# A change to a kernel

A Trainium2 kernel in raw Bass. Each change is traced through the code before it is run; then its result is given, and at the end why.

## The inputs

The reference program's inputs, by name, type and shape:

~~~text
dense_ctx: float32 [2048, 16]
ids: int32 [2048, 40]
tbl_0: float32 [125000, 64]
tbl_1: float32 [1000, 64]
tbl_2: float32 [12500, 64]
tbl_3: float32 [1000, 64]
tbl_4: float32 [125000, 64]
tbl_5: float32 [1250, 64]
tbl_6: float32 [125000, 64]
tbl_7: float32 [1250, 64]
tbl_8: float32 [1000, 64]
tbl_9: float32 [1000, 64]
tbl_10: float32 [1000, 64]
tbl_11: float32 [1000, 64]
tbl_12: float32 [1000, 64]
tbl_13: float32 [1000, 64]
tbl_14: float32 [1000, 64]
tbl_15: float32 [1250, 64]
tbl_16: float32 [1250, 64]
tbl_17: float32 [12500, 64]
tbl_18: float32 [1000, 64]
tbl_19: float32 [1000, 64]
tbl_20: float32 [1250, 64]
tbl_21: float32 [1000, 64]
tbl_22: float32 [1000, 64]
tbl_23: float32 [1250, 64]
tbl_24: float32 [12500, 64]
tbl_25: float32 [12500, 64]
tbl_26: float32 [12500, 64]
tbl_27: float32 [1250, 64]
tbl_28: float32 [1000, 64]
tbl_29: float32 [1000, 64]
tbl_30: float32 [12500, 64]
tbl_31: float32 [1250, 64]
tbl_32: float32 [12500, 64]
tbl_33: float32 [1250, 64]
tbl_34: float32 [1250, 64]
tbl_35: float32 [1250, 64]
tbl_36: float32 [1250, 64]
tbl_37: float32 [1250, 64]
tbl_38: float32 [1250, 64]
tbl_39: float32 [1250, 64]
W_top1: float32 [796, 512]
b_top1: float32 [512]
W_top2: float32 [512, 256]
b_top2: float32 [256]
W_top3: float32 [256, 1]
L0_rec_W: float32 [780, 64, 64]
~~~

## The kernel

This version passes the check below.

~~~python
import concourse.bass as bass
from concourse import mybir
from contextlib import ExitStack
BATCH, FIELDS, DIM = 2048, 40, 64
PAIRS = FIELDS * (FIELDS - 1) // 2
DENSE, H1, H2 = 16, 512, 256
VOCAB = [125000, 1000, 12500, 1000, 125000, 1250, 125000, 1250, 1000, 1000, 1000, 1000, 1000, 1000, 1000,
         1250, 1250, 12500, 1000, 1000, 1250, 1000, 1000, 1250, 12500, 12500, 12500, 1250, 1000, 1000,
         12500, 1250, 12500, 1250, 1250, 1250, 1250, 1250, 1250, 1250]
P = 128
CB = 512
CHUNKS = BATCH // CB
SUB = CB // P
T = FIELDS // 2
ROW_F = 8
ROW_I = P // ROW_F
ROW_T = T - ROW_F // 2
def step_list(blocks, rows):
    steps, visits = [], []
    for lo, hi in blocks:
        ks = [2 * i + h for j in range(T // 4) for i in (j, T // 2 - 1 - j) for h in (0, 1)] if hi == T else range(hi)
        for k in ks:
            first, v = len(steps), len(visits)
            if k % 2 and k > lo:
                steps.append(("half", v, k - 1, None))
                visits[-1][2] = first
            by_row = rows and 2 * k + 1 < ROW_I
            full = [("full", v, k, t) for t in range(max(lo, k + 1), ROW_T if by_row else hi)]
            if by_row:
                apart = (len(full) - 2) // 4
                for h in (0, 1):
                    if len(steps) % 2:
                        steps.append(full.pop(0))
                    for a in (0, 1):
                        steps += [("row", v, k, (h, a))] + full[:apart]
                        full = full[apart:]
            steps += full
            visits.append([k, first, len(steps) - 1])
    return steps, visits
N = T * T // 2
ZSTEPS = 32
Z_ORDER = [0, 1, 2, 3, 6, 4, 5]
ZG = len(Z_ORDER)
ZTWO = 2
DENSE_BLOCK, DENSE_ROW = 5, 96
LASTK = DENSE_ROW + DENSE
WS = 5
WSLOTS = N // WS
WRING = 4
RAWRING = 3
WCOLS = 2 * P
HALF = WS * WCOLS // 2
SPLIT_BEFORE = [4, 7, 10, 12, 14]
XRING = 4
GRING = 4
PRING = 4
UBUF = 3
TSTEPS = T // 2
STAGE_LAG = 2
LAG = 2
M1, M2 = H1 // P, H2 // P
TOP_GROUPS = M1 + M2 + 1
W12_AT = [10, 17, 22, 26]
TOP_AT = list(range(2, 80, 5)) + list(range(80, 146, 3))
def pair(i, j):
    return i * FIELDS - i * (i + 1) // 2 + (j - i - 1)
TOPS = ([(1, m, q, q == Z_ORDER[-1]) for m in range(M1) for q in Z_ORDER] +
        [(2, m, q, q == M1 - 1) for m in range(M2) for q in range(M1)] +
        [(3, 0, q, q == M2 - 1) for q in range(M2)])
class Plan:
    def __init__(self, first, prefetch):
        self.first = first
        self.steps, self.visits = (step_list([(0, 4), (4, 8), (8, 12), (12, T)], False) if first else
                                   step_list([(0, T)], True))
        self.columns = [n for n, s in enumerate(self.steps) if s[0] != "row"]
        self.rows = [n for n, s in enumerate(self.steps) if s[0] == "row"]
        self.batches = len(self.columns) // 2
        self.groups = -(-len(self.columns) // ZSTEPS)
        self.places = []
        pair_at = None
        for n, s in enumerate(self.steps):
            if s[0] == "row" and s[3][1] == 0:
                pair_at = [n, n + 1]
                self.places.append(pair_at)
            elif s[0] == "row":
                self.places.append(pair_at)
                pair_at = None
            else:
                self.places.append([n + 1] if pair_at else [n])
        self.free_after = [max(n for n in range(N) if set(self.places[n]) & set(range(x * WS, x * WS + WS)))
                           for x in range(WSLOTS)]
        assert self.groups == (ZG if first else ZG - 1) and len(self.columns) % PRING == 0
        assert len(self.steps) == N and len(self.visits) % XRING == 0
        out = []
        tops = [] if first else list(TOPS)
        own = 0
        staged = 0 if first else 2
        split = loaded = 0
        later = []
        own_at = {21: 4, 30: 5, 43: 6, 53: 7, 63: 8, 72: 9}
        ahead = [86 + 11 * i if first else 24 + 17 * i for i in range(TSTEPS)]
        queue = [(t, e) for t in range(GRING) for e in (0, 1)] if prefetch else []
        summed = 0
        def take_later(n):
            while later and later[0][0] <= n:
                out.append(later.pop(0)[1])
        def need(t):
            nonlocal own, split, loaded
            while first and own <= t // 2:
                while own < len(SPLIT_BEFORE) and split < SPLIT_BEFORE[own]:
                    out.extend([("split", split), ("split low", split)])
                    split += 1
                    if loaded < WRING:
                        out.append(("load", loaded))
                        loaded += 1
                out.append(("transpose", 0, own))
                own += 1
        for n, (kind, v, k, t) in enumerate(self.steps):
            need(k + 1 if kind == "half" else t)
            if n in own_at:
                need(2 * own_at[n])
            take_later(n)
            more = True
            while staged <= v or more and staged < len(self.visits) and (
                    staged < XRING or self.visits[staged - XRING][2] < n) and (
                    not first or self.visits[staged][0] // 2 < own):
                more = False
                out.append(("stage", 0, staged))
                room = self.visits[staged][1] - n
                low = n + (min(STAGE_LAG, room // 3) if first else 0)
                later.append((low, ("low", 0, staged)))
                later.append((low + (min(2, room // 3) if first else min(8, room // 2)), ("spread", 0, staged)))
                staged += 1
            while later and staged > 0 and any(o[2] <= v for _, o in later if o[0] != "split low"):
                out.append(later.pop(0)[1])
            assert staged > v
            take_later(n)
            while first and split < WSLOTS and (split - 8) * WS <= n:
                out += [("split", split), ("split low", split)]
                split += 1
            while first and loaded < WSLOTS and (loaded - WRING + 1) * WS <= n:
                assert loaded < split
                out.append(("load", loaded))
                loaded += 1
            if n in TOP_AT and tops:
                out.append(("top", tops.pop(0)))
            out.append(("pairs", n))
            if prefetch and n in ahead:
                i = ahead.index(n)
                while queue and queue[0][0] <= 2 * i + 1:
                    out.append(("gather",) + queue.pop(0))
                out.append(("transpose", 1, i))
                queue += [(t, e) for t in (2 * i + GRING, 2 * i + GRING + 1) if t < T for e in (0, 1)]
            if queue and (not first and n % 4 == 0 or first and own == TSTEPS and (n % 3 == 0 or queue[0][0] < GRING)):
                out.append(("gather",) + queue.pop(0))
            if kind == "row":
                out.append(("reduce", n))
            if summed < self.batches and self.columns[2 * summed + 1] + LAG <= n:
                self.add_sum(out, summed)
                summed += 1
        assert staged == len(self.visits) and not later and not queue and not tops
        for j in range(summed, self.batches):
            self.add_sum(out, j)
        if prefetch:
            out += [("stage", 1, 0), ("low", 1, 0), ("stage", 1, 1), ("low", 1, 1), ("spread", 1, 0), ("spread", 1, 1)]
        out.append(("last z",))
        self.order = out
        uses = [o for o in out if o[0] in ("pairs", "transpose", "turn")]
        self.buffer = {o: i % UBUF for i, o in enumerate(uses)}
        self.before = {o: uses[i - UBUF] if i >= UBUF else None for i, o in enumerate(uses)}
    def add_sum(self, out, j):
        out.append(("sum", j))
        if self.rows and j + 1 == Z_ORDER.index(6) * ZSTEPS // 2:
            assert [o for o in out if o[0] == "reduce"][-1][1] == self.rows[-1]
            out.append(("turn",))
    def block(self, g):
        order = [q for q in Z_ORDER if q != 6 or not self.rows]
        return order[g]
    def z_place(self, m, h):
        g = m // ZSTEPS
        s = 2 * (m - g * ZSTEPS) + h
        ways = 3 if g == self.groups - 1 else 4
        return g, s % ways, s // ways
    def z_rows(self):
        out = []
        for m, n in enumerate(self.columns):
            kind, _, k, t = self.steps[n]
            for h in (0, 1):
                g, c, q = self.z_place(m, h)
                row = self.block(g) * P + 32 * c + 2 * q
                if kind == "half":
                    out.append((row + 1, pair(2 * (k + h), 2 * (k + h) + 1)))
                else:
                    out += [(row + e, pair(2 * k + h, 2 * t + e)) for e in (0, 1)]
        for n in self.rows:
            _, _, k, h = self.steps[n]
            i = 2 * k + h[0]
            out += [(6 * P + ROW_F * i + f, pair(i, FIELDS - ROW_F + f)) for f in range(ROW_F)]
        return out
FIRST, MIDDLE, LAST = Plan(True, True), Plan(False, True), Plan(False, False)
def slot_pieces():
    where = {(s[0],) + s[2:]: MIDDLE.places[i][0] for i, s in enumerate(MIDDLE.steps)}
    pieces = []
    for n, (kind, _, k, t) in enumerate(FIRST.steps):
        if (kind, k, t) in where:
            pieces.append((where[kind, k, t] * WCOLS, WCOLS, n * WCOLS))
        else:
            pieces += [(where["row", k, (h, 0)] * WCOLS + (t - ROW_T) * P, P, n * WCOLS + h * P) for h in (0, 1)]
    slots = [[] for _ in range(WSLOTS)]
    for at, size, source in sorted(pieces):
        slot, at = slots[at // (WS * WCOLS)], at % (WS * WCOLS)
        if slot and slot[-1][0] + slot[-1][1] == at and slot[-1][2] + slot[-1][1] == source:
            slot[-1] = (slot[-1][0], slot[-1][1] + size, slot[-1][2])
        else:
            slot.append((at, size, source))
    return slots
SLOT_PIECES = slot_pieces()
def loads_until(c, s):
    if isinstance(c, int) and c == 0:
        return s // WRING + 1
    return (WSLOTS // WRING + (c - 1) * sum(len(SLOT_PIECES[x]) for x in range(s % WRING, WSLOTS, WRING)) +
            sum(len(SLOT_PIECES[x]) for x in range(s % WRING, s + 1, WRING)))
def sums_before(c):
    if isinstance(c, int) and c == 0:
        return 0
    return FIRST.batches + (c - 1) * MIDDLE.batches
def visits_before(c):
    if isinstance(c, int) and c == 0:
        return 0
    return len(FIRST.visits) + (c - 1) * T
def pair_tower(nc, ids, tables, w_pairs, dense, w1, b1, w2, b2, w3, y):
    f32, f32r = mybir.dt.float32, mybir.dt.float32r
    i32, u32 = mybir.dt.int32, mybir.dt.uint32
    ALU = mybir.AluOpType
    ACT = mybir.ActivationFunctionType
    ctx = ExitStack()
    with ctx:
        def sb(name, shape, dt=f32):
            return ctx.enter_context(nc.sbuf_tensor(name, shape, dt))
        def sem(name):
            return ctx.enter_context(nc.semaphore(name))
        w_split = nc.dram_tensor("w_split", (P, N * WCOLS), f32, kind="Internal").ap()
        weights = sb("weights", [P, WRING, WS * WCOLS], f32r)
        staged = sb("staged", [P, XRING, 2, 2, CB], f32r)
        index_now = sb("index_now", [P, SUB * FIELDS], i32)
        gathered = sb("gathered", [P, GRING, SUB, 2 * DIM])
        emb = sb("emb", [P, 2 * T, CB])
        last_fields = sb("last_fields", [P, SUB, ROW_F * DIM])
        prod = sb("prod", [P, PRING, 2, CB])
        row_prod = sb("row_prod", [P, 2, ROW_F * DIM])
        row_sums = sb("row_sums", [P, SUB, P])
        z = sb("z", [P, ZG + ZTWO, CB])
        top_space = sb("top_space", [P, (M1 + 1) * CB + 2 * ZG * P])
        h1 = top_space[:, 0:M1 * CB].rearrange("p (m n) -> p m n", m=M1)
        ysb = top_space[0:1, M1 * CB:(M1 + 1) * CB]
        w12s = top_space[:, (M1 + 1) * CB:].rearrange("p (b q n) -> p b q n", b=2, q=ZG)
        raw = top_space[:, 0:RAWRING * HALF].rearrange("p (r n) -> p r n", r=RAWRING)
        high = top_space[:, RAWRING * HALF:2 * RAWRING * HALF].rearrange("p (r n) -> p r n", r=RAWRING)
        h2 = z[:, 3:3 + M2, :]
        w3s = sb("w3s", [P, M2])
        b1s = sb("b1s", [P, M1])
        b2s = sb("b2s", [P, M2])
        ident = sb("ident", [P, P])
        band = sb("band", [P, 62])
        u = ctx.enter_context(nc.psum_tensor("u", [P, UBUF, 2, CB], f32))
        zacc = ctx.enter_context(nc.psum_tensor("zacc", [P, CB], f32))
        tacc = ctx.enter_context(nc.psum_tensor("tacc", [P, CB], f32))
        index_loaded = sem("index_loaded")
        small_loaded = sem("small_loaded")
        w12_loaded = [sem(f"w12_loaded{i}") for i in (0, 1)]
        dense_loaded = sem("dense_loaded")
        ident_made = sem("ident_made")
        band_made = sem("band_made")
        raw_loaded = [sem(f"raw_loaded{i}") for i in range(RAWRING)]
        high_ready = sem("high_ready")
        split_ready = sem("split_ready")
        w_stored = [sem(f"w_stored{i}") for i in range(RAWRING)]
        w_loaded = [sem(f"w_loaded{i}") for i in range(WRING)]
        rows_gathered = [sem(f"rows_gathered{i}") for i in range(GRING)]
        rows_transposed = sem("rows_transposed")
        emb_ready = sem("emb_ready")
        last_kept = sem("last_kept")
        rows_reduced = sem("rows_reduced")
        rows_turned = sem("rows_turned")
        x_high = sem("x_high")
        x_low_first = sem("x_low_first")
        x_low_rest = sem("x_low_rest")
        staged_ready = sem("staged_ready")
        u_ready = sem("u_ready")
        prod_ready = sem("prod_ready")
        sums_done = sem("sums_done")
        z_copied = sem("z_copied")
        top_ready = sem("top_ready")
        top_copied = sem("top_copied")
        out_stored = sem("out_stored")
        block = ctx.enter_context(nc.Block())
        def emb_base(c, ahead):
            if isinstance(c, int):
                return (c + ahead) % 2 * T
            return (c - 1) * T if ahead else (2 - c) * T
        def z_block(c, ago, q):
            if q >= ZTWO:
                return z[:, q, :]
            if isinstance(c, int):
                return z[:, q + ZG * ((c - ago) % 2), :]
            place = (c - 1) * ZG + q if ago else (2 - c) * ZG + q
            return z[:, bass.ds(place, 1), :].rearrange("p o n -> p (o n)")
        def top_group(item):
            layer, m, _, _ = item
            return {1: 0, 2: M1, 3: M1 + M2}[layer] + m
        def last_accumulator(item):
            return (tacc[:, :], u[:, 0, 0, :], u[:, 0, 1, :])[top_group(item) % 3]
        def alone(engine, c):
            if not isinstance(c, int):
                engine.nop(nofuse=True)
        def chunks(engine, body):
            body(0, FIRST)
            with engine.Fori(1, CHUNKS - 1) as c:
                body(c, MIDDLE)
            body(CHUNKS - 1, LAST)
        def low_parts(engine, c, ahead, v, plan):
            k = MIDDLE.visits[v][0] if ahead else plan.visits[v][0]
            engine.wait_ge(x_high, visits_before(c + ahead) + v + 1)
            alone(engine, c)
            for e in (0, 1):
                own = slice(e * DIM, (e + 1) * DIM)
                x = emb[own, bass.ds(emb_base(c, ahead) + k, 1), :].rearrange("p o n -> p (o n)")
                ins = engine.tensor_tensor(staged[own, v % XRING, e, 1, :], x,
                                           staged[own, v % XRING, e, 0, :].bitcast(f32), ALU.subtract)
            ins.then_inc(x_low_first if plan is FIRST and not ahead else x_low_rest, 1)
        def split_low(engine, s):
            engine.wait_ge(high_ready, s + 1)
            engine.tensor_tensor(raw[:, s % RAWRING, :], raw[:, s % RAWRING, :], high[:, s % RAWRING, :],
                                 ALU.subtract).then_inc(split_ready, 1)
        @block.sync
        def _(sp):
            def load_raw(s):
                if s >= RAWRING:
                    sp.wait_ge(w_stored[s % RAWRING], (s // RAWRING) * 32)
                sp.dma_start(raw[:, s % RAWRING, :], w_pairs[:, s * HALF:(s + 1) * HALF]
                             ).then_inc(raw_loaded[s % RAWRING], 16)
            for s in range(RAWRING):
                load_raw(s)
            sp.dma_start(w3s[:, :], w3).then_inc(small_loaded, 16)
            sp.dma_start(b1s[:, :], b1).then_inc(small_loaded, 16)
            sp.dma_start(b2s[:, :], b2).then_inc(small_loaded, 16)
            for o in FIRST.order:
                if o[0] == "split low":
                    s = o[1]
                    sp.wait_ge(split_ready, s + 1)
                    for part, rows in ((high, slice(0, DIM)), (raw, slice(DIM, P))):
                        sp.dma_start(w_split[rows, s * 2 * HALF:(s + 1) * 2 * HALF].rearrange("p (h n) -> h p n", h=2),
                                     part[:, s % RAWRING, :]).then_inc(w_stored[s % RAWRING], 16)
                    if 1 <= s < WSLOTS - RAWRING + 1:
                        load_raw(s - 1 + RAWRING)
                elif o[0] == "load":
                    s = o[1]
                    sp.wait_ge(w_stored[s % RAWRING], (s // RAWRING + 1) * 32)
                    if s >= WRING:
                        sp.wait_ge(u_ready, (s - WRING + 1) * WS)
                    sp.dma_start(weights[:, s % WRING, :].bitcast(f32),
                                 w_split[:, s * WS * WCOLS:(s + 1) * WS * WCOLS]).then_inc(w_loaded[s % WRING], 16)
            def load_w12(image, b):
                if b < M1:
                    sp.dma_start(w12s[:, b % 2, :, :],
                                 w1[:, bass.ds(image, 1), b, :, :].rearrange("p o q n -> p (o q) n")
                                 ).then_inc(w12_loaded[b % 2], 16)
                else:
                    sp.dma_start(w12s[:, b % 2, 0:M1, :], w2[:, b - M1, :, :]).then_inc(w12_loaded[b % 2], 16)
            def body(c, plan):
                if plan is FIRST:
                    return
                image = 1 if plan is LAST else c - 1
                for s in range(WSLOTS):
                    if s < WRING:
                        sp.wait_ge(u_ready, (c - 1) * N + MIDDLE.free_after[s - WRING] + 1)
                    else:
                        sp.wait_ge(u_ready, c * N + plan.free_after[s - WRING] + 1)
                    if s < 2:
                        load_w12(image, s)
                    for at, size, source in SLOT_PIECES[s]:
                        sp.dma_start(weights[:, s % WRING, at:at + size].bitcast(f32),
                                     w_split[:, source:source + size]).then_inc(w_loaded[s % WRING], 16)
                    if s in W12_AT:
                        b = 2 + W12_AT.index(s)
                        sp.wait_ge(top_ready, (c - 1) * TOP_GROUPS + b - 1)
                        load_w12(image, b)
            chunks(sp, body)
            for b in range(M1 + M2):
                sp.wait_ge(top_ready, (CHUNKS - 1) * TOP_GROUPS + b - 1 if b > 1 else
                           (CHUNKS - 2) * TOP_GROUPS + M1 + M2 + b - 1)
                load_w12(1, b)
        @block.gpsimd
        def _(pool):
            pool.memset(ident[:, :], 0.0).then_inc(ident_made, 1)
            pool.wait_ge(ident_made, 1)
            pool.affine_select(out=ident[:, :], in_=ident[:, :], compare_op=ALU.not_equal, fill=1.0, base=0,
                               pattern=[[-1, P]], channel_multiplier=1).then_inc(ident_made, 1)
            def load_index(c):
                if not (isinstance(c, int) and c == 0):
                    for i in range(GRING):
                        pool.wait_ge(rows_gathered[i], c * (T // GRING * 2 * SUB * 16))
                alone(pool, c)
                pool.dma_start(index_now[:, :], ids[:, bass.ds(c * SUB * FIELDS, SUB * FIELDS)]
                               ).then_inc(index_loaded, 16)
                pool.wait_ge(index_loaded, (c + 1) * 16)
            def gather(c, t, e):
                if not (isinstance(c, int) and c == 0 and t < GRING):
                    pool.wait_ge(rows_transposed, c * TSTEPS + (t - GRING) // 2 + 1)
                    if t < GRING and not (isinstance(c, int) and c == 1):
                        pool.wait_ge(last_kept, 2 * (c - 1))
                pool.nop(nofuse=True)
                for s in range(SUB):
                    col = s * FIELDS + 2 * t + e
                    pool.indirect_dma_start(
                        out=gathered[:, t % GRING, s, e * DIM:(e + 1) * DIM], out_offset=None,
                        in_=tables[2 * t + e],
                        in_offset=bass.IndirectOffsetOnAxis(ap=index_now[:, col:col + 1].bitcast(u32), axis=0),
                    ).then_inc(rows_gathered[t % GRING], 16)
            load_index(0)
            for t in range(T):
                for e in (0, 1):
                    gather(0, t, e)
            def gathers_landed(c, t, e):
                for tt, halves in ((t, e + 1), (t - 1, 2)):
                    if tt >= 0:
                        pool.wait_ge(rows_gathered[tt % GRING],
                                     (c * (T // GRING) + tt // GRING) * (2 * SUB * 16) + halves * SUB * 16)
            def body(c, plan):
                gathered_last = (c, T - 1, 1)
                for o in plan.order:
                    if o[0] == "gather":
                        if o[1:] == (0, 0):
                            load_index(c + 1)
                        gather(c + 1, o[1], o[2])
                        gathered_last = (c + 1, o[1], o[2])
                    elif o[0] == "low" and not (plan is FIRST and o[1] == 0):
                        if gathered_last:
                            gathers_landed(*gathered_last)
                        low_parts(pool, c, o[1], o[2], plan)
                        pool.wait_ge(x_low_rest, (c + o[1] - 1) * T + o[2] + 1)
                        gathered_last = None
            chunks(pool, body)
        def slot_is_new(c, v):
            return isinstance(c, int) and c == 0 and v < XRING
        def staged_slot_free(engine, c, v, plan):
            if v >= XRING:
                engine.wait_ge(u_ready, c * N + plan.visits[v - XRING][2] + 1)
            elif not slot_is_new(c, v):
                engine.wait_ge(u_ready, (c - 1) * N + last_use(v) + 1)
        def last_use(v):
            return max(p.visits[len(p.visits) - XRING + v][2] for p in (FIRST, MIDDLE))
        @block.scalar
        def _(act):
            def copy_emb(c, ahead, i, plan):
                act.wait_ge(rows_transposed, (c + ahead) * TSTEPS + i + 1)
                if not (isinstance(c, int) and c + ahead < 2):
                    act.wait_ge(prod_ready, (c + ahead - 1) * N)
                alone(act, c)
                nc.scalar.activation(emb[:, bass.ds(emb_base(c, ahead) + 2 * i, 2), :],
                                     u[:, plan.buffer["transpose", ahead, i], :, :], ACT.Copy).then_inc(emb_ready, 1)
                if ahead and 2 * i >= ROW_T:
                    if not (isinstance(c, int) and c == 0):
                        act.wait_ge(prod_ready, c * N + plan.rows[-1] + 1)
                    for h in (0, 1):
                        t = 2 * i + h
                        ins = nc.scalar.activation(last_fields[:, :, (t - ROW_T) * P:(t - ROW_T + 1) * P],
                                                   gathered[:, t % GRING, :, :], ACT.Copy)
                    ins.then_inc(last_kept, 1)
            def stage(c, ahead, v, plan):
                k = MIDDLE.visits[v][0] if ahead else plan.visits[v][0]
                act.wait_ge(emb_ready, (c + ahead) * TSTEPS + k // 2 + 1)
                staged_slot_free(act, c + ahead, v, plan)
                alone(act, c)
                for e in (0, 1):
                    x = emb[e * DIM:(e + 1) * DIM, bass.ds(emb_base(c, ahead) + k, 1), :].rearrange("p o n -> p (o n)")
                    for half in (0, 1):
                        ins = nc.scalar.activation(staged[half * DIM:(half + 1) * DIM, v % XRING, e, 0, :], x,
                                                   ACT.Copy)
                ins.then_inc(x_high, 1)
            def spread(c, ahead, v):
                if isinstance(c, int) and c + ahead == 0:
                    act.wait_ge(x_low_first, v + 1)
                else:
                    act.wait_ge(x_low_rest, (c + ahead - 1) * T + v + 1)
                for e in (0, 1):
                    low = staged[:, v % XRING, e, 1, :]
                    ins = nc.scalar.activation(low[(1 - e) * DIM:(2 - e) * DIM, :],
                                               low[e * DIM:(e + 1) * DIM, :].bitcast(f32), ACT.Copy)
                ins.then_inc(staged_ready, 1)
            def split_high(s):
                act.wait_ge(raw_loaded[s % RAWRING], (s // RAWRING + 1) * 16)
                nc.scalar.activation(high[:, s % RAWRING, :].bitcast(f32r), raw[:, s % RAWRING, :], ACT.Copy
                                     ).then_inc(high_ready, 1)
            def copy_z(c, g, plan):
                act.wait_ge(sums_done, sums_before(c) + min((g + 1) * ZSTEPS // 2, plan.batches))
                if not (isinstance(c, int) and c == 0):
                    if g == ZTWO:
                        act.wait_ge(top_ready, (c - 1) * TOP_GROUPS + M1)
                    elif g == ZTWO + 1:
                        act.wait_ge(top_ready, c * TOP_GROUPS)
                    alone(act, c)
                q = plan.block(g)
                rows = DENSE_ROW if q == DENSE_BLOCK else P
                nc.scalar.activation(z_block(c, 0, q)[0:rows, :], zacc[0:rows, :], ACT.Copy).then_inc(z_copied, 1)
                if g == ZTWO:
                    act.dma_start(z[DENSE_ROW:LASTK, DENSE_BLOCK, :],
                                  dense[:, bass.ds(c * CB, CB)]).then_inc(dense_loaded, 16)
            def copy_top(c, item, tacc):
                layer, m, _, _ = item
                act.wait_ge(top_ready, c * TOP_GROUPS + top_group(item) + 1)
                if layer == 1:
                    ins = nc.scalar.activation(h1[:, m, :], tacc[:, :], ACT.Relu, bias=b1s[:, m:m + 1])
                elif layer == 2:
                    ins = nc.scalar.activation(h2[:, m, :], tacc[:, :], ACT.Relu, bias=b2s[:, m:m + 1])
                else:
                    ins = nc.scalar.activation(ysb, tacc[0:1, :], ACT.Copy)
                ins.then_inc(top_copied, 1)
                if layer == 3:
                    act.wait_ge(top_copied, (c + 1) * TOP_GROUPS)
                    act.dma_start(y[:, bass.ds(c * CB, CB)], ysb).then_inc(out_stored, 16)
                    act.wait_ge(out_stored, (c + 1) * 16)
            def body(c, plan):
                for o in plan.order:
                    if o[0] == "transpose":
                        copy_emb(c, o[1], o[2], plan)
                    elif o[0] == "stage":
                        stage(c, o[1], o[2], plan)
                    elif o[0] == "spread":
                        spread(c, o[1], o[2])
                    elif o[0] == "split":
                        split_high(o[1])
                    elif o[0] == "sum" and (o[1] + 1) * 2 % ZSTEPS == 0:
                        copy_z(c, (o[1] + 1) * 2 // ZSTEPS - 1, plan)
                    elif o[0] == "turn":
                        act.wait_ge(rows_turned, c)
                        nc.scalar.activation(z[:, 6, :], u[:, plan.buffer[o], 0, :], ACT.Copy).then_inc(z_copied, 1)
                    elif o[0] == "last z":
                        copy_z(c, plan.groups - 1, plan)
                    elif o[0] == "top" and o[1][3]:
                        copy_top(c - 1, o[1], tacc)
            act.wait_ge(small_loaded, 3 * 16)
            chunks(act, body)
            for item in TOPS:
                if item[3]:
                    copy_top(CHUNKS - 1, item, last_accumulator(item))
        @block.vector
        def _(dve):
            dve.memset(band[:, :], 0.0).then_inc(band_made, 1)
            dve.wait_ge(band_made, 1)
            dve.memset(band[0:DIM, 30:31], 1.0).then_inc(band_made, 1)
            dve.memset(band[DIM:P, 31:32], 1.0).then_inc(band_made, 1)
            def multiply(c, n, plan):
                kind, _, k, t = plan.steps[n]
                if plan is FIRST:
                    dve.wait_ge(emb_ready, (k + 1 if kind == "half" else t) // 2 + 1)
                elif n == 0:
                    dve.wait_ge(emb_ready, (c + 1) * TSTEPS)
                    dve.wait_ge(last_kept, 2 * c)
                dve.wait_ge(u_ready, c * N + n + 1)
                products = u[:, plan.buffer["pairs", n], :, :]
                if kind == "row":
                    j = plan.rows.index(n)
                    if j:
                        dve.wait_ge(rows_reduced, (c - 1) * 2 * ROW_I + j)
                    a = t[1]
                    nc.vector.tensor_tensor(row_prod[:, :, :], products, last_fields[:, 2 * a:2 * a + 2, :],
                                            ALU.mult).then_inc(prod_ready, 1)
                    return
                m = plan.columns.index(n)
                if not (isinstance(c, int) and c == 0 and m < PRING):
                    dve.wait_ge(sums_done, sums_before(c) + (m - PRING) // 2 + 1)
                alone(dve, c)
                if kind == "half":
                    x = emb[:, bass.ds(emb_base(c, 0) + k, 2), :]
                else:
                    x = emb[:, bass.ds(emb_base(c, 0) + t, 1), :].broadcast_to([P, 2, CB])
                nc.vector.tensor_tensor(prod[:, m % PRING, :, :], products, x, ALU.mult).then_inc(prod_ready, 1)
            def reduce_rows(c, n, plan):
                dve.wait_ge(prod_ready, c * N + n + 1)
                _, _, k, (h, a) = plan.steps[n]
                q = ROW_F * (2 * k + h)
                nc.vector.tensor_reduce(row_sums[:, 2 * a:2 * a + 2, q:q + ROW_F],
                                        row_prod[:, :, :].rearrange("p s (f e) -> p s f e", f=ROW_F),
                                        axis=mybir.AxisListType.X, op=ALU.add).then_inc(rows_reduced, 1)
            def body(c, plan):
                for o in plan.order:
                    if o[0] == "low" and plan is FIRST and o[1] == 0:
                        low_parts(dve, c, o[1], o[2], plan)
                    elif o[0] == "split low":
                        split_low(dve, o[1])
                    elif o[0] == "pairs":
                        multiply(c, o[1], plan)
                    elif o[0] == "reduce":
                        reduce_rows(c, o[1], plan)
            chunks(dve, body)
        @block.tensor
        def _(pe):
            def transpose_step(c, ahead, i, b):
                for h in (0, 1):
                    t = 2 * i + h
                    turns = (c + ahead) * (T // GRING) + t // GRING + 1
                    pe.wait_ge(rows_gathered[t % GRING], turns * (2 * SUB * 16))
                    for s in range(SUB):
                        last = nc.tensor.transpose(u[:, b, h, s * P:(s + 1) * P],
                                                   gathered[:, t % GRING, s, :], ident[:, :])
                last.then_inc(rows_transposed, 1)
            def pair_step(c, n, plan):
                kind, v, k, t = plan.steps[n]
                place = plan.places[n][0]
                for s in sorted({x // WS for x in plan.places[n]}):
                    if n and s <= max(x // WS for y in plan.places[:n] for x in y):
                        continue
                    pe.wait_ge(w_loaded[s % WRING], loads_until(c, s) * 16)
                if n == plan.visits[v][1] or n == 0:
                    pe.wait_ge(staged_ready, visits_before(c) + v + 1)
                w0 = place % (WRING * WS) * WCOLS
                w = weights[:, :, :].rearrange("p r n -> p (r n)")[:, w0:w0 + len(plan.places[n]) * WCOLS]
                out = u[:, plan.buffer["pairs", n], :, :]
                if kind == "row":
                    h, a = t
                    x = staged[:, v % XRING, h, :, :]
                    for b in (0, 1):
                        for part in (0, 1):
                            last = nc.tensor.matmul(out[:, b, :], x[:, part, (2 * a + b) * P:(2 * a + b + 1) * P], w,
                                                    start=(part == 0), stop=(part == 1))
                else:
                    for h in (0, 1):
                        x = staged[:, v % XRING, h, :, :] if kind == "full" else staged[:, (v - 1 + h) % XRING, 0, :, :]
                        for part in (0, 1):
                            last = nc.tensor.matmul(out[:, h, :], w[:, h * P:(h + 1) * P], x[:, part, :],
                                                    start=(part == 0), stop=(part == 1))
                last.then_inc(u_ready, 1)
            def sum_step(c, j, plan):
                pe.wait_ge(prod_ready, c * N + plan.columns[2 * j + 1] + 1)
                if j % (ZSTEPS // 2) == 0 and not (isinstance(c, int) and c == 0 and j == 0):
                    g = j // (ZSTEPS // 2)
                    pe.wait_ge(z_copied, c * ZG + (Z_ORDER.index(plan.block(g - 1)) + 1 if g else 0))
                tiles = [plan.z_place(m, h)[:2] for m in range(len(plan.columns)) for h in (0, 1)]
                for m in (2 * j, 2 * j + 1):
                    for h in (0, 1):
                        g, cg, q = plan.z_place(m, h)
                        last = nc.tensor.matmul(zacc[32 * cg:32 * cg + 32, :], band[:, 30 - 2 * q:62 - 2 * q],
                                                prod[:, m % PRING, h, :], start=(q == 0),
                                                stop=(g, cg) not in tiles[2 * m + h + 1:])
                last.then_inc(sums_done, 1)
            def turn_rows(c, b):
                pe.wait_ge(rows_reduced, c * 2 * ROW_I)
                for s in range(SUB):
                    last = nc.tensor.transpose(u[:, b, 0, s * P:(s + 1) * P], row_sums[:, s, :], ident[:, :])
                last.then_inc(rows_turned, 1)
            def top_step(now, ago, item, tacc):
                c = now - ago
                layer, m, q, end = item
                if q == 0:
                    group = top_group(item)
                    if ago:
                        if isinstance(c, int) and c > 0 or group:
                            pe.wait_ge(top_copied, c * TOP_GROUPS + group)
                    elif group == 0:
                        pe.wait_ge(top_copied, c * TOP_GROUPS)
                        pe.wait_ge(prod_ready, CHUNKS * N)
                    elif layer == 1:
                        if group == 3:
                            pe.wait_ge(top_copied, c * TOP_GROUPS + 1)
                    elif m == 0:
                        pe.wait_ge(top_copied, c * TOP_GROUPS + group)
                if layer < 3 and q == 0:
                    b = m if layer == 1 else M1 + m
                    pe.wait_ge(w12_loaded[b % 2], ((M1 + M2) // 2 * c + b // 2 + 1) * 16)
                if layer == 1 and m == 0:
                    pe.wait_ge(z_copied, c * ZG + Z_ORDER.index(q) + 1)
                    if q == DENSE_BLOCK:
                        pe.wait_ge(dense_loaded, (c + 1) * 16)
                if layer == 1:
                    rows = LASTK if q == DENSE_BLOCK else P
                    last = nc.tensor.matmul(tacc[:, :], w12s[0:rows, m % 2, q, :], z_block(now, ago, q)[0:rows, :],
                                            start=(q == 0), stop=end)
                elif layer == 2:
                    last = nc.tensor.matmul(tacc[:, :], w12s[:, (M1 + m) % 2, q, :], h1[:, q, :],
                                            start=(q == 0), stop=end)
                else:
                    last = nc.tensor.matmul(tacc[0:1, :], w3s[:, q:q + 1], h2[:, q, :], start=(q == 0), stop=end)
                if end:
                    last.then_inc(top_ready, 1)
            pe.wait_ge(ident_made, 2)
            pe.wait_ge(band_made, 3)
            pe.wait_ge(small_loaded, 3 * 16)
            def body(c, plan):
                begun = False
                for o in plan.order:
                    if o[0] in ("pairs", "transpose", "turn"):
                        if not begun and plan is not FIRST:
                            pe.wait_ge(emb_ready, (c + 1) * TSTEPS)
                            pe.wait_ge(prod_ready, c * N)
                            pe.wait_ge(z_copied, c * ZG - 1)
                        begun = True
                        if plan.before[o]:
                            if plan.before[o][0] == "pairs":
                                pe.wait_ge(prod_ready, c * N + plan.before[o][1] + 1)
                            elif plan.before[o][0] == "turn":
                                pe.wait_ge(z_copied, c * ZG + Z_ORDER.index(6) + 1)
                            else:
                                pe.wait_ge(emb_ready, (c + plan.before[o][1]) * TSTEPS + plan.before[o][2] + 1)
                    if o[0] == "pairs":
                        pair_step(c, o[1], plan)
                    elif o[0] == "transpose":
                        transpose_step(c, o[1], o[2], plan.buffer[o])
                    elif o[0] == "sum":
                        sum_step(c, o[1], plan)
                    elif o[0] == "turn":
                        turn_rows(c, plan.buffer[o])
                    elif o[0] == "top":
                        top_step(c, 1, o[1], tacc)
            chunks(pe, body)
            for item in TOPS:
                top_step(CHUNKS - 1, 0, item, last_accumulator(item))
def kernel(**inputs):
    import numpy as np
    import concourse.bacc as bacc
    from concourse.bass_utils import run_bass_kernel_spmd
    nc = bacc.Bacc("TRN2", target_bir_lowering=False, num_devices=1)
    arrays = {}
    def given(name, a):
        a = np.ascontiguousarray(a)
        arrays[name] = a
        return nc.dram_tensor(name, a.shape, mybir.dt.from_np(a.dtype), kind="ExternalInput").ap()
    ids = np.asarray(inputs["ids"])
    ids = given("ids", ids.reshape(CHUNKS * SUB, P, FIELDS).transpose(1, 0, 2).reshape(P, -1))
    tables = [given(f"tbl_{f}", np.asarray(inputs[f"tbl_{f}"])) for f in range(FIELDS)]
    w = np.asarray(inputs["L0_rec_W"])
    w_pairs = np.zeros((DIM, N, 2, P), w.dtype)
    for n, (kind, _, k, t) in enumerate(FIRST.steps):
        for h in (0, 1):
            if kind == "half":
                w_pairs[:, n, h, DIM:] = w[pair(2 * (k + h), 2 * (k + h) + 1)]
            else:
                for e in (0, 1):
                    w_pairs[:, n, h, e * DIM:(e + 1) * DIM] = w[pair(2 * k + h, 2 * t + e)]
    w_pairs = given("w_pairs", w_pairs.reshape(DIM, WSLOTS, 2, HALF).transpose(2, 0, 1, 3).reshape(P, -1))
    top1 = np.asarray(inputs["W_top1"])
    w1 = np.zeros((2, ZG * P, H1), top1.dtype)
    for image, plan in enumerate((FIRST, MIDDLE)):
        for row, p in plan.z_rows():
            w1[image, row] = top1[p]
        w1[image, DENSE_BLOCK * P + DENSE_ROW:DENSE_BLOCK * P + LASTK] = top1[PAIRS:]
    w1 = given("w_top1", w1.reshape(2, ZG, P, M1, P).transpose(2, 0, 3, 1, 4))
    w2 = given("w_top2", np.asarray(inputs["W_top2"]).reshape(M1, P, M2, P).transpose(1, 2, 0, 3))
    w3 = given("w_top3", np.asarray(inputs["W_top3"]).reshape(M2, P).T)
    b1 = given("b_top1", np.asarray(inputs["b_top1"]).reshape(M1, P).T)
    b2 = given("b_top2", np.asarray(inputs["b_top2"]).reshape(M2, P).T)
    dense = given("dense", np.asarray(inputs["dense_ctx"]).T)
    y = nc.dram_tensor("y", (BATCH, 1), mybir.dt.float32, kind="ExternalOutput").ap()
    pair_tower(nc, ids, tables, w_pairs, dense, w1, b1, w2, b2, w3, y.rearrange("b o -> o b"))
    r = run_bass_kernel_spmd(nc, [arrays], core_ids=[0])
    return r.results[0]["y"]
~~~

## The check

Each version is built for the chip and then run in the instruction-level simulator with its race detector on. The run must end, and the outputs must be finite and agree with the reference within bounds. A version can fail by a data race, a semaphore race, a deadlock, NaN or inf, wrong values, a read of memory that it has not written, or a refusal by the build. The simulator fills memory that was never written with NaN and refuses most reads of bytes that still belong to an earlier tile.

## Change 1, to the kernel above

~~~diff
--- before.py
+++ after.py
@@ -50,12 +50,13 @@
 RAWRING = 3
 WCOLS = 2 * P
 HALF = WS * WCOLS // 2
-SPLIT_BEFORE = [4, 7, 10, 12, 14]
+SPLIT_BEFORE = [4, 8, 12, 15, 17]
 XRING = 4
 GRING = 4
 PRING = 4
 UBUF = 3
 TSTEPS = T // 2
+SPLIT_LAG = 2
 STAGE_LAG = 2
 LAG = 2
 M1, M2 = H1 // P, H2 // P
@@ -97,8 +98,9 @@
         staged = 0 if first else 2
         split = loaded = 0
         later = []
+        half_split = []
         own_at = {21: 4, 30: 5, 43: 6, 53: 7, 63: 8, 72: 9}
-        ahead = [86 + 11 * i if first else 24 + 17 * i for i in range(TSTEPS)]
+        ahead = [82 + 12 * i if first else 24 + 17 * i for i in range(TSTEPS)]
         queue = [(t, e) for t in range(GRING) for e in (0, 1)] if prefetch else []
         summed = 0
         def take_later(n):
@@ -107,6 +109,8 @@
         def need(t):
             nonlocal own, split, loaded
             while first and own <= t // 2:
+                while half_split:
+                    out.append(half_split.pop(0)[1])
                 while own < len(SPLIT_BEFORE) and split < SPLIT_BEFORE[own]:
                     out.extend([("split", split), ("split low", split)])
                     split += 1
@@ -135,11 +139,14 @@
                 out.append(later.pop(0)[1])
             assert staged > v
             take_later(n)
-            while first and split < WSLOTS and (split - 8) * WS <= n:
-                out += [("split", split), ("split low", split)]
+            while first and split < WSLOTS and (split - 7) * WS <= n:
+                out.append(("split", split))
+                half_split.append((n + SPLIT_LAG, ("split low", split)))
                 split += 1
+            while half_split and half_split[0][0] <= n:
+                out.append(half_split.pop(0)[1])
             while first and loaded < WSLOTS and (loaded - WRING + 1) * WS <= n:
-                assert loaded < split
+                assert ("split low", loaded) in out
                 out.append(("load", loaded))
                 loaded += 1
             if n in TOP_AT and tops:
~~~

### Trace

1. The diff, hunk by hunk.
 - Constants: `SPLIT_BEFORE` becomes [4, 8, 12, 15, 17]; `SPLIT_LAG = 2` is new. This sets how many of the 40 weight splits precede the transposes `own` 0 to 4.
 - `half_split = []` is new, and `ahead` for FIRST becomes `82 + 12 * i`. This touches `gathered`, `u` and `emb`.
 - `need` drains `half_split` before its own splits.
 - The step loop emits "split" from `(split - 7) * WS <= n` and defers "split low" by two steps. This touches `raw`, `high`, `high_ready`, `split_ready`, `raw_loaded` and `w_stored`.
 - The assert now asks for `("split low", loaded) in out`.
 - No tile, shape or instruction changes. MIDDLE and LAST are guarded by `first`, so their orders stay as they were.

2. FIRST's steps. Block (0,4) gives 8 steps (n 0 to 7), (4,8) gives 24 (8 to 31), (8,12) gives 40 (32 to 71), and (12,20) gives 128 (72 to 199). Step 0 is full k=0, t=1; step 1 is k=0, t=2.

3. First trip, n=0. `need(1)` enters with own=0. It emits split and low 0 to 3 with loads 0 to 3, then transpose 0. Stage 0 follows with `room` = 0, so its low and spread also come out at n=0. The split loop then runs: (4-7)*5 = -15, -10, -5 and 0 are all <= 0, so splits 4, 5, 6 and 7 are emitted with their lows due at n=2. Then comes pairs 0.

4. Four splits are open against `RAWRING = 3`. Does ScalarE hang on one of them? `split_high(6)` waits on `raw_loaded[0]` for 48. Raw 6 is loaded by sync at low 4 (`load_raw(s - 1 + RAWRING)`), after `split_ready` 5. So ScalarE stands at split 6 until VectorE runs low 4. In VectorE's order, low 4 comes after pairs 0.

5. What pairs 0 needs: `emb_ready` 1 (transpose 0's copy, earlier on ScalarE) and `u_ready` 1. TensorE's step 0 needs `w_loaded[0]` 16 and `staged_ready` 1. Load 0 follows store 0 on sync. Spread 0 stands before split 4 on ScalarE. None of these lies behind split 6.

6. When does low 4 appear? At n=1, `need(2)` finds own=1 <= 1, and `out.append(half_split.pop(0)[1])` drains lows 4 to 7 ahead of transpose 1. VectorE's low 4 needs `high_ready` 5. Split 4 needs raw 4, loaded at low 2; split 5 needs raw 5, loaded at low 3. Both are available. Sync then stores 4, waits `w_stored[0]` >= 64 (stores 0 and 3) and loads raw 6; split 6 runs. Low 5 leads to raw 7, with `w_stored[1]` >= 64 from stores 1 and 4; split 7 runs. Lows 6 and 7 follow. The inversion resolves, and transpose 1 comes behind split 7 on ScalarE with nothing that splits 6 and 7 need waiting on it meanwhile.

7. Can split s overwrite `high` or `raw` while they are still being stored? ScalarE writes `high[s % 3]` only after raw s has landed, and sync issues that load only after `w_stored[s % 3]` reaches (s // 3) * 32, which counts both stores of s-3. VectorE rewrites `raw` in place only after `high_ready` s+1, by which time ScalarE's read is complete. Deferring the low widens only the interval between these two waits.

8. Order of the lows. `split_ready` and `high_ready` are counters, so lows must come in order of s. At n=5 split 8 is emitted, with its low at 7. At n=8 `need(4)` drains an empty list and emits pairs 9 to 11. At n=10 `need(6)` emits 12 to 14; at n=21 `own_at` gives 15 and 16. At n=50 split 17, low at 52; 18 at 55, low at 57. At n=72 low 21, split at 70, is drained by `need(18)`. The last is split 39 at n=160, low at 162. All 40 lows come out, ascending, and each `need` drains before it adds.

9. Middle waits. Split s at n=5(s-7) needs low s-2, emitted several steps earlier. Could sync block at a load before that low? Load s is emitted at n=5(s-3) and waits `u_ready` (s-3)*5, meaning steps 0 to n-1, all earlier in the order. No cycle arises.

10. Does the assert hold? Load 4 at n=5 has low 4 from n=1; load 7 at n=20 has low 7; load 17 at n=70 has low 17 from 52; load 39 at n=180 has low 39 from 162. The load waits `w_stored[s % 3]` at (s // 3 + 1) * 32, whose store precedes it on sync. Store s+3 cannot stand in for store s, because its raw load waited for s in full. The Trainium skill's DMA page warns about two in-flight transfers sharing one semaphore; here both DMAs of a store are awaited through the full 32.

11. `ahead`: positions 82, 94, ..., 190, all below 200. `own == TSTEPS` holds from n=72, so the eight first gathers go out at n=72 to 79, before transpose i=0 at 82. Gather t=0 of chunk 1 waits `rows_transposed` 10 - 2 + 1 = 9, which is chunk 0's pair 8, the last user of slot 0. Later ones are queued after transpose i, and any left are forced before transpose i+2. At n=166 t=18 and 19 are queued; they are out before 190, so `not queue` holds.

12. Is a PSUM buffer of `u` reused too early at the moved places? `buffer` and `before` are rebuilt from the final order, and TensorE waits `prod_ready` or `emb_ready` of the use three back. Transpose 9 at n=190 is copied on ScalarE before stages (1,0) and (1,1). Its `last_fields` copies complete ahead of chunk 1's `last_kept` 2 wait. For c=0 the ahead `emb` half has no earlier reader.

13. Aliasing: `raw` and `high` share `top_space` with `h1` and `w12s`. Sync reaches chunk 1's first `load_w12` only after loads 37, 38 and 39 have waited on the last stores, and the stores follow ScalarE's and VectorE's last accesses. This is closed by those waits.

14. Weighing: the riskiest new access is split 6 at n=0, queued on ScalarE before low 4. The drain in `need` at n=1 closes it, with only pairs 0 between, and pairs 0 does not depend on the blocked part. Arithmetic is untouched. The forecast is a pass.

Verdict before the run: it passes the check (chance of passing: 93 in 100).

### Result

The version passed the check.

## Why change 1 passed

A near version deadlocked:

~~~text
DeadlockException: Deadlock detected!
simulate(): machine quiescent with 9 timeline(s) still parked — deadlock:
  Core 0: ACT waits for PE, PE waits for ACT.
  The program has branches, so an instruction said to be still to come may never run.
  Core 0: ACT is stuck at I-3531 (Activation, kernel.py:460): rows_transposed (Sem123) is 10 and must be >= 11. PE I-8860 (Matmult, kernel.py:605) would add 1, but comes 17 instructions after I-8840, where PE is stuck; 19 more instructions would add to it.
[cut]
~~~

From that version to this one:

~~~diff
--- before.py
+++ after.py
@@ -51,5 +51,5 @@
 WCOLS = 2 * P
 HALF = WS * WCOLS // 2
-SPLIT_BEFORE = [5, 9, 13, 17, 19]
+SPLIT_BEFORE = [4, 8, 12, 15, 17]
 XRING = 4
 GRING = 4
@@ -57,4 +57,5 @@
 UBUF = 3
 TSTEPS = T // 2
+SPLIT_LAG = 2
 STAGE_LAG = 2
 LAG = 2
@@ -98,6 +99,7 @@
         split = loaded = 0
         later = []
+        half_split = []
         own_at = {21: 4, 30: 5, 43: 6, 53: 7, 63: 8, 72: 9}
-        ahead = [68 + 13 * i if first else 24 + 17 * i for i in range(TSTEPS)]
+        ahead = [82 + 12 * i if first else 24 + 17 * i for i in range(TSTEPS)]
         queue = [(t, e) for t in range(GRING) for e in (0, 1)] if prefetch else []
         summed = 0
@@ -108,4 +110,6 @@
             nonlocal own, split, loaded
             while first and own <= t // 2:
+                while half_split:
+                    out.append(half_split.pop(0)[1])
                 while own < len(SPLIT_BEFORE) and split < SPLIT_BEFORE[own]:
                     out.extend([("split", split), ("split low", split)])
@@ -136,9 +140,12 @@
             assert staged > v
             take_later(n)
-            while first and split < WSLOTS and (split - 8) * WS <= n:
-                out += [("split", split), ("split low", split)]
+            while first and split < WSLOTS and (split - 7) * WS <= n:
+                out.append(("split", split))
+                half_split.append((n + SPLIT_LAG, ("split low", split)))
                 split += 1
+            while half_split and half_split[0][0] <= n:
+                out.append(half_split.pop(0)[1])
             while first and loaded < WSLOTS and (loaded - WRING + 1) * WS <= n:
-                assert loaded < split
+                assert ("split low", loaded) in out
                 out.append(("load", loaded))
                 loaded += 1
~~~

The easiest place to break is the order of the last own transpose against the first one for the next chunk. `rows_transposed` is one running count: `copy_emb` waits for `(c + ahead) * TSTEPS + i + 1`, so the copy of `("transpose", 1, 0)` needs 11. That holds only if all ten of chunk 0's transposes come earlier in the order. `own_at` with `72: 9` calls `need(18)` at n=72 and emits own transpose 9. `82 + 12 * i` puts the next chunk's first at n=82, after it.

The near version used `68 + 13 * i`. At n=68 only own transposes 0 to 8 were out, so the next chunk's first brought the count to 10. ScalarE parked at "10 and must be >= 11". TensorE reuses that `u` buffer three uses later, likely at pairs 71, and waits there for `emb_ready` 11 from ScalarE. Own transpose 9, which would add the increment, stands behind it at n=72. The message's "19 more instructions" agrees: 20 increments in FIRST and 10 in MIDDLE, less 10 done and I-8860.

The rule comes from the code's counters and the message. The delayed lows are also sound: `need` drains `half_split` at n=1, before transpose 1, so split 6 gets its raw load.

The trace in hindsight. The forecast was right. Step 11 came nearest to the deciding fact: "`own == TSTEPS` holds from n=72", with the first `ahead` at 82. It used this for the gathers and their wait of 9, and did not set it against the wait of 11 in `copy_emb`, the point where the near version deadlocked. Steps 3 to 6 correctly closed the other real risk, split 6 queued on ScalarE before low 4. The pass settles, for the simulator, the deferred lows and the moved transposes. A chip run is not run.

To carry over. When a schedule change moves next-chunk work earlier while one semaphore counts both chunks in a fixed order, check that the last current-chunk producer still precedes the first next-chunk one, here n=72 against the first value of `ahead`.
